# A change to a kernel

A Trainium2 kernel in Tile for eight cores. Each change is traced through the code before it is run; then its result is given, and at the end why.

## The inputs

From the reference program:

~~~python
kernel_name = 'mk_adj_preln_d2_adj_r2_ae166f'
~~~

The reference program's inputs, by name, type and shape, before any split over the cores:

~~~text
x: bfloat16 [1354, 512]
adj: bfloat16 [1354, 1354]
L0_gnn_W1: bfloat16 [512, 64]
L0_gnn_W2: bfloat16 [64, 64]
L0_gnn_W3: bfloat16 [512, 64]
L0_gnn_U1_0: bfloat16 [512, 512]
L0_gnn_U1_1: bfloat16 [512, 512]
L0_gnn_U2_0: bfloat16 [512, 512]
L0_gnn_U2_1: bfloat16 [512, 512]
L0_gnn_gamma: bfloat16 [512]
L0_gnn_beta: bfloat16 [512]
~~~

## The kernel

This version passes the check below.

~~~python
from contextlib import ExitStack
from collections import deque
from itertools import chain
import numpy as np
import concourse.bass as bass
import concourse.tile as tile
from concourse import mybir
from concourse.masks import make_identity
N = 1354
D = 512
DA = 64
C = 8
R = 170
S = 176
H = 88
H1 = R - H
NQ = C * S
KC = 11
L7 = N - 7 * R
NB = R - 128
BR = 3 * NB
BF = mybir.dt.bfloat16
F32 = mybir.dt.float32
I32 = mybir.dt.int32
ALU = mybir.AluOpType
ACT = mybir.ActivationFunctionType
AX = mybir.AxisListType
GROUPS = [list(range(8))]
P_TOP = 0.9
EPS = 1e-5
T_LO = 14490
NBIT = 11
HD = D // 2
PE_STEP = 1.35
ACT_STEP = 0.7
SIDE = 1.0 + 2.0**-10
UNIT = 1 << 16
def input_shard_spec():
    return {}
def kernel(tc, ins, outs):
    nc = tc.nc
    out = outs[0]
    x, adj = ins["x"], ins["adj"]
    W1, W2, W3 = ins["L0_gnn_W1"], ins["L0_gnn_W2"], ins["L0_gnn_W3"]
    U10, U11 = ins["L0_gnn_U1_0"], ins["L0_gnn_U1_1"]
    U20, U21 = ins["L0_gnn_U2_0"], ins["L0_gnn_U2_1"]
    gamma, beta = ins["L0_gnn_gamma"], ins["L0_gnn_beta"]
    pid = nc.sync.partition_id()
    why = "the index is below 8, so the rows stay inside the tensor"
    off = nc.s_assert_within(pid * R, min_val=0, max_val=7 * R, skip_runtime_bounds_check_because=why)
    off2 = nc.s_assert_within(
        pid * R + (L7 - ((pid + 1) // C) * (R - L7)), min_val=L7, max_val=N - (R - L7),
        skip_runtime_bounds_check_because=why,
    )
    row_ok = np.ones((C, 2, H), np.float32)
    row_ok[:, 1, H1:] = 0.0
    row_ok[7, 1, L7 - H :] = 0.0
    row_ok_t = nc.inline_tensor(row_ok.transpose(0, 2, 1).reshape(C * H, 2).copy(), name="row_ok")
    ET = mybir.EngineType
    with (
        tc.sbuf_pool(name="sb", bufs=1) as sb,
        tc.psum_pool(name="ps", bufs=1) as ps,
        tc.manual_schedule(engines={ET.PE, ET.Activation, ET.DVE, ET.Pool}),
    ):
        nc.scalar.preload_act_table_set("natural_log_exp_and_others")
        xm = sb.tile([H, 2, D], BF, name="xm")
        nc.gpsimd.memset(xm[64:H, 1, :], 0.0)
        def alloc_kt(nm):
            kt = sb.tile([DA + 1, NQ + 128], BF, name="kt" + nm)
            return kt, kt[0:DA, 0:NQ].rearrange("k (a r j) -> k a r j", a=2, r=C)
        def opened(dst, sems=1):
            stack = ExitStack()
            cc = stack.enter_context(tc.collective(replica_groups=GROUPS, shared_outs=[dst], sems=sems))
            return stack, cc
        kts = [alloc_kt("0"), alloc_kt("1")]
        kt_open = opened(kts[0][1])
        ident = sb.tile([128, 128], BF, name="ident")
        make_identity(nc, ident[:])
        identf = sb.tile([128, 128], F32, name="identf")
        make_identity(nc, identf[:])
        def own_rows(dst, src, width, eng):
            eng.dma_start(dst[:, 0, 0:width], src[bass.ds(off, H), :])
            eng.dma_start(dst[0 : L7 - H, 1, 0:width], src[bass.ds(off + H, L7 - H), :])
            eng.dma_start(dst[L7 - H : H1, 1, 0:width], src[bass.ds(off2, R - L7), :])
        own_rows(xm, x, D, nc.sync)
        w13 = sb.tile([128, 4, 128], BF, name="w13")
        nc.scalar.dma_start(w13[:, :, 0:DA], W3.rearrange("(c p) k -> p c k", p=128))
        nc.scalar.dma_start(w13[:, :, DA:128], W1.rearrange("(c p) k -> p c k", p=128))
        w2 = sb.tile([128, DA], BF, name="w2")
        nc.scalar.dma_start(w2[DA:128, :], W2[:, :])
        raw = sb.tile([H, 2, 8 * R], BF, name="raw")
        nc.gpsimd.memset(raw[:, :, N : 8 * R], 0.0)
        nc.gpsimd.memset(raw[64:H, 1, :], 0.0)
        own_rows(raw, adj, N, nc.sync)
        rok = sb.tile([H, 2], F32, name="rok")
        nc.sync.dma_start(rok[:], row_ok_t[bass.ds(pid * H, H), :])
        epst = sb.tile([128, 1], F32, name="epst")
        nc.vector.memset(epst[:], EPS)
        ones = sb.tile([128, 128], BF, name="ones")
        nc.vector.memset(ones[:], 1.0)
        onef = sb.tile([128, 1], F32, name="onef")
        nc.vector.memset(onef[:], 1.0)
        onesf = sb.tile([H, 128], F32, name="onesf")
        nc.gpsimd.memset(onesf[:], 1.0)
        def big(dt=F32):
            return ps.tile([128, 3, 512 if dt is F32 else 1024], dt, name="big", tag="big")
        def two():
            return ps.tile([128, 2, 512], F32, name="two", tag="two")
        def one(shape=(128, 512), dt=F32, tag="one", bufs=2):
            return ps.tile(list(shape), dt, name=tag, tag=tag, bufs=bufs)
        def tiny(shape):
            return one(shape, F32, "lb", 1)
        def rstd_of(rstd, mv):
            nc.scalar.activation(rstd, mv, ACT.Ln, bias=epst[0:H])
            nc.scalar.activation(rstd, rstd, ACT.Exp, scale=-0.5)
        def stats(mv, st, src):
            nc.vector.bn_stats(st, src)
            nc.vector.bn_aggr(mv, st)
        def aug(nm):
            kt = kts[int(nm)][0]
            nc.gpsimd.memset(kt[0:DA, NQ:], 0.0)
            nc.gpsimd.memset(kt[DA : DA + 1, 0:NQ], 0.0)
            v = kt[DA : DA + 1, 704:NQ].rearrange("p (r j) -> p r j", r=C)
            nc.gpsimd.memset(v[:, :, H1:H], -1e30)
            nc.gpsimd.memset(v[:, 7, L7 - H : H], -1e30)
            nc.gpsimd.memset(kt[DA : DA + 1, NQ:], -1e30)
            qt = sb.tile([DA + 1, S], BF, name="qt" + nm)
            nc.gpsimd.memset(qt[DA : DA + 1, :], 1.0)
            qb = sb.tile([DA + 1, 3, BR], BF, name="qb" + nm)
            nc.gpsimd.memset(qb[:], 0.0)
            for q in range(3):
                nc.gpsimd.memset(qb[DA : DA + 1, q, q * NB : (q + 1) * NB], 1.0)
            return kt, qt, qb
        att_in = [aug("0")]
        hg = sb.tile([H, 2, 640], BF, name="hg")
        hn = sb.tile([H, D], BF, name="hn")
        h = hg[:, :, 0:D]
        st0 = sb.tile([H, 2, 6], F32, name="st0")
        mv0 = sb.tile([H, 2, 2], F32, name="mv0")
        rstd0 = sb.tile([H, 2], F32, name="rstd0")
        nb0 = sb.tile([H, 1], F32, name="nb0")
        for a in range(2):
            stats(mv0[:, a, :], st0[:, a, :], xm[:, a, :])
        rstd_of(rstd0[:], mv0[:, :, 1])
        nc.vector.tensor_scalar(nb0[:], mv0[:, 1, 0:1], rstd0[:, 1:2], -1.0, op0=ALU.mult, op1=ALU.mult)
        nc.vector.tensor_scalar(
            hn[:], xm[:, 0, :], mv0[:, 0, 0:1], rstd0[:, 0:1], op0=ALU.subtract, op1=ALU.mult
        )
        nc.scalar.activation(hg[:, 1, 0:D], xm[:, 1, :], ACT.Relu, bias=nb0[:], scale=rstd0[:, 1:2])
        nc.vector.tensor_scalar_max(hg[:, 0, 0:D], hn[:], 0.0)
        def transpose_own(dst, src, engs):
            for c2 in range(2):
                pt = one((128, 2, 2, 128), BF)
                for a in range(2):
                    for cc in range(2):
                        c = c2 * 2 + cc
                        nc.tensor.transpose(
                            pt[:, cc, a, 0:H], src[:, a, c * 128 : (c + 1) * 128], ident[0:H, 0:H]
                        )
                engs[c2](
                    dst[:, c2 * 2 : c2 * 2 + 2, :].rearrange("p c (a i) -> p c a i", a=2),
                    pt[:, :, :, 0:H],
                )
        hT = sb.tile([128, 4, S], BF, name="hT")
        transpose_own(hT, hg, (nc.scalar.copy, nc.vector.tensor_copy))
        pq = one()
        for c in range(4):
            nc.tensor.matmul(pq[:, 0:S], w13[:, c, :], hT[:, c, :], start=c == 0, stop=c == 3)
        kq = sb.tile([128, S], BF, name="kq")
        nc.vector.tensor_copy(kq[0:DA, :], pq[0:DA, 0:S])
        def gather(dst, src, pat, **kw):
            with tc.collective(replica_groups=GROUPS, shared_outs=[dst], sems=1) as cc:
                (recv,) = cc.sems
                cc.remote_dma_broadcast_einops(dst, src, remote_sem=recv, **pat, **kw)
                cc.wait_inc(recv, 16, acquire=[dst])
        def gather_rows(dst, src):
            with tc.collective(replica_groups=GROUPS, shared_outs=[dst[:]], sems=2) as cc:
                for a in range(2):
                    da = dst[a * 64 : (a + 1) * 64]
                    cc.remote_dma_broadcast_einops(
                        da, src[:, a, :], remote_sem=cc.sems[a],
                        repeat="R (x c) f -> S (R x) c f", sizes={"c": KC},
                    )
                for a in range(2):
                    cc.wait_inc(cc.sems[a], 16, acquire=[dst[a * 64 : (a + 1) * 64]])
        def gather_kt(opened_, dst, src):
            stack, cc = opened_
            (recv,) = cc.sems
            cc.remote_dma_broadcast_einops(
                dst, src, remote_sem=recv, repeat="R k (a j) -> S k a R j", sizes={"a": 2}
            )
            cc.wait_inc(recv, 16, acquire=[dst])
            stack.close()
        gather_kt(kt_open, kts[0][1], kq[0:DA, :])
        nc.scalar.copy(kq[DA:128, :], pq[DA:128, 0:S])
        blk = sb.tile([128, 3, NB], F32, name="blk")
        for q in range(3):
            nc.vector.tensor_tensor(blk[:, q, :], identf[:, 0:NB], identf[:, NB : 2 * NB], ALU.add)
            nc.vector.tensor_tensor(blk[:, q, :], blk[:, q, :], identf[:, 2 * NB : BR], ALU.add)
        blk2 = blk[0:BR].rearrange("p a b -> p (a b)")
        def set_qb(qt, qb, eng):
            for q in range(3):
                eng(qb[0:DA, q, q * NB : (q + 1) * NB], qt[0:DA, 128:R])
        adjm = sb.tile([H, 2, NQ], BF, name="adjm")
        gap = adjm[:, :, 704:NQ].rearrange("p a (r j) -> p a r j", r=C)
        for a2 in range(2):
            nc.gpsimd.memset(gap[:, a2, :, H1:H], 0.0)
        for a2 in range(2):
            rv = raw[:, a2, :].rearrange("p (r i) -> p r i", r=C)
            for a, (j0, w) in enumerate(((0, H), (H, H1))):
                nc.vector.tensor_scalar(
                    adjm[:, a2, a * 704 : (a + 1) * 704].rearrange("p (r j) -> p r j", r=C)[:, :, 0:w],
                    rv[:, :, j0 : j0 + w], rok[:, a2 : a2 + 1], None, op0=ALU.mult,
                )
        rs = sb.tile([H, 2, 2], F32, name="rs")
        mT = sb.tile([128, KC, S], BF, name="mT")
        pq2 = one()
        nc.tensor.matmul(pq2[0:DA, 0:S], w2[DA:128, :], kq[DA:128, :], start=True, stop=True)
        nc.scalar.copy(att_in[0][1][0:DA, :], pq2[0:DA, 0:S])
        set_qb(att_in[0][1], att_in[0][2], nc.vector.tensor_copy)
        pn = one((128, 2, 128))
        for a in range(2):
            for c in range(4):
                nc.tensor.matmul(
                    pn[0:H, a, 0:DA], hT[:, c, a * H : (a + 1) * H], w13[:, c, 0:DA],
                    start=c == 0, stop=c == 3,
                )
            nc.tensor.matmul(
                pn[0:H, a, DA:128], kq[DA:128, a * H : (a + 1) * H], w2[DA:128, :],
                start=True, stop=True,
            )
        nc.scalar.copy(hg[:, :, D:640], pn[0:H, :, :])
        for a in range(2):
            nc.scalar.activation(
                mT[0:H].rearrange("p c i -> p (c i)")[:, 0:NQ], adjm[:, a, :], ACT.Copy,
                accum_out=rs[:, 0, a : a + 1],
            )
        adjc = sb.tile([128, KC, S], BF, name="adjc")
        with tc.collective(replica_groups=GROUPS, shared_outs=[adjc[:]], sems=4) as cc:
            for a2 in range(2):
                for a in range(2):
                    cc.remote_dma_broadcast_einops(
                        adjc[a2 * 64 : (a2 + 1) * 64, :, a * H : (a + 1) * H],
                        adjm[:, a2, a * 704 : (a + 1) * 704],
                        remote_sem=cc.sems[2 * a2 + a],
                        rearrange="R (x c) (S j) -> S (R x) c j", sizes={"c": KC},
                    )
            for a2 in range(2):
                for a in range(2):
                    cc.wait_inc(
                        cc.sems[2 * a2 + a], 16,
                        acquire=[adjc[a2 * 64 : (a2 + 1) * 64, :, a * H : (a + 1) * H]],
                    )
        HG = sb.tile([128, KC, 640], BF, name="HG", tag="HG")
        gather_rows(HG, hg)
        u10, u11, u20, u21 = [
            sb.tile([128, 4, D], BF, name=nm) for nm in ("u10", "u11", "u20", "u21")
        ]
        gam = sb.tile([H, D], BF, name="gam")
        bet = sb.tile([H, D], BF, name="bet")
        def load_late():
            for t, u in ((u10, U10), (u11, U11), (u21, U21), (u20, U20)):
                nc.scalar.dma_start(t[:], u.rearrange("(c p) k -> p c k", p=128))
            nc.scalar.dma_start(gam[:], gamma[:].partition_broadcast(H))
            nc.scalar.dma_start(bet[:], beta[:].partition_broadcast(H))
        adjT = sb.tile([128, KC, S], BF, name="adjT")
        s2 = sb.tile([128, KC, S], BF, name="s2")
        SF = sb.tile([128, KC, 2, C, H], BF, name="SF")
        SFv = SF[:].rearrange("p c a r (x b) -> p c (a r x) b", x=8)
        def adjacency():
            for c4 in range(0, KC, 4):
                n = min(4, KC - c4)
                item, pt = yield from hold("one", lambda: one((128, 4, 256), BF))
                for q in range(n):
                    for a in range(2):
                        nc.tensor.transpose(
                            pt[:, q, a * H : (a + 1) * H], adjm[:, a, c4 + q : NQ : KC], ident[0:H, 0:H]
                        )
                later(item, 0.65, lambda c4=c4, n=n, pt=pt: nc.scalar.copy(
                    adjT[:, c4 : c4 + n, :], pt[:, 0:n, 0:S]
                ))
                yield 0.35
            yield from until(item)
        def gather_sf():
            with tc.collective(replica_groups=GROUPS, shared_outs=[SF[:]], sems=2) as cc:
                for a in range(2):
                    cc.remote_dma_broadcast_einops(
                        SF[:, :, a], s2[:, :, a * H : (a + 1) * H], remote_sem=cc.sems[a],
                        repeat="R p c i -> S p c R i",
                    )
                for a in range(2):
                    cc.wait_inc(cc.sems[a], 16, acquire=[SF[:, :, a]])
        att_in.append(aug("1"))
        evq = deque()
        closing = []
        spare = [None]
        def warm(n):
            for _ in range(n):
                nc.tensor.matmul(spare[0][:, 0, :], ident[:], HG[:, 0, 0:512], start=True, stop=True)
        rings = {"one": (2, []), "two": (1, []), "spare": (1, [])}
        def hold(tag, alloc):
            n, ring = rings[tag]
            while (len(ring) >= n and not ring[-n][0]) or (closing and tag == "one"):
                yield None
            item = [False, 0.0, None]
            ring.append(item)
            return item, alloc()
        def later(item, cost, fn):
            item[1], item[2] = cost, fn
            evq.append(item)
        def until(item):
            while not item[0]:
                yield None
        def evacuate(budget):
            while evq and budget > 0.0:
                item = evq.popleft()
                budget -= item[1]
                item[2]()
                item[0] = True
        step = [0]
        def from_step(k):
            while step[0] < k:
                yield None
        def settle():
            evacuate(1e9)
        ea = sb.tile([128, NQ], BF, name="ea")
        fa = sb.tile([128, NQ], BF, name="fa")
        eb = sb.tile([BR, 512], BF, name="eb")
        fb = sb.tile([BR, 512], BF, name="fb")
        eT = sb.tile([128, KC, S], BF, name="eT")
        nc.gpsimd.memset(eT[:, :, R:S], 1.0)
        tT = sb.tile([128, S], BF, name="tT")
        nc.gpsimd.memset(tT[:, R:S], 1.0)
        def keep_warm(rhs, n):
            if n <= 0:
                return
            pw = big()[:, 0, :]
            for _ in range(n):
                nc.tensor.matmul(pw, ident[0 : rhs.shape[0], :], rhs, start=True, stop=True)
        def e_transposed():
            for c0 in (0, 6):
                n = min(6, KC - c0)
                item, pt = yield from hold("one", lambda: one((128, 1024), BF))
                for c in range(c0, c0 + n):
                    nc.tensor.transpose(
                        pt[:, (c - c0) * 128 : (c - c0 + 1) * 128], ea[:, c:NQ:KC], ident[:]
                    )
                later(item, 0.7, lambda c0=c0, n=n, pt=pt: nc.scalar.copy(
                    eT[:, c0 : c0 + n, 0:128], pt[:, 0 : n * 128].rearrange("p (c f) -> p c f", c=n)
                ))
                yield 0.4
            item, pt = yield from hold("one", lambda: one((128, 4, 128), BF))
            for cl in range(4):
                nc.tensor.transpose(
                    pt[:, cl, 0:BR], eb[:, cl * 128 : (cl + 1) * 128], ident[0:BR, 0:BR]
                )
            def copies():
                nc.scalar.copy(
                    eT[:, 0:8, 128:R].rearrange("p (s c) r -> p c s r", s=2),
                    pt[:, :, 0 : 2 * NB].rearrange("p c (s r) -> p c s r", s=2),
                )
                nc.scalar.copy(eT[:, 8:11, 128:R], pt[:, 0:3, 2 * NB : BR])
            later(item, 0.7, copies)
            yield 0.25
        fs = sb.tile([128, NQ], BF, name="fs")
        def attention(idx, works, mid=None):
            kt, qt, qb = att_in[idx]
            nm = str(idx)
            cth = sb.tile([128, 2], F32, name="cth" + nm)
            nth = sb.tile([128, 1], F32, name="nth" + nm)
            w0 = sb.tile([128, 1], F32, name="w0" + nm)
            cnt = sb.tile([128, 1], F32, name="cnt" + nm)
            half = 1 << 7
            t2 = sb.tile([128, 3], I32, name="t2" + nm)
            tm = sb.tile([128, 3], I32, name="tm" + nm)
            t_first = T_LO + (1 << (NBIT - 1))
            nc.vector.memset(t2[:, 0:1], (t_first - half) * UNIT)
            nc.vector.memset(t2[:, 1:3], t_first * UNIT)
            thf, taf, tbf = [t2[:, i : i + 1].bitcast(F32) for i in range(3)]
            mass = sb.tile([128, 2], F32, name="mass" + nm)
            g2 = sb.tile([128, 3], F32, name="g2" + nm)
            nc.vector.memset(g2[:], 0.0)
            la = big()
            for g, (c0, w) in enumerate(((0, 512), (512, 512), (1024, 384))):
                nc.tensor.matmul(la[:, g, 0:w], qt[:, 0:128], kt[:, c0 : c0 + w], start=True, stop=True)
            lb = one((128, 512), F32, "lb", 1)
            for q in range(3):
                for cl in range(4):
                    c = 4 * q + cl
                    col = kt[:, c:NQ:KC] if c < KC else kt[:, NQ : NQ + 128]
                    nc.tensor.matmul(
                        lb[0:BR, cl * 128 : (cl + 1) * 128], qb[:, q, :], col,
                        start=q == 0 and cl == 0, stop=q == 2, skip_group_check=True,
                    )
            late = mid() if mid else None
            laf = la[:].rearrange("p g f -> p (g f)")[:, 0:NQ]
            m = sb.tile([128, 8], F32, name="m" + nm)
            for g, w in enumerate((512, 512, 384)):
                nc.vector.reduce_max(m[:, 4 + g : 5 + g], la[:, g, 0:w], axis=AX.X)
            nc.vector.reduce_max(m[:, 0:1], m[:, 4:7], axis=AX.X)
            nc.vector.tensor_scalar(m[:, 1:2], m[:, 0:1], -1.0, None, op0=ALU.mult)
            z = sb.tile([128, 2], F32, name="z" + nm)
            nc.scalar.activation(ea[:], laf, ACT.Exp, bias=m[:, 1:2], accum_out=z[:, 0:1])
            nc.vector.reduce_max(m[0:BR, 2:3], lb[0:BR, :], axis=AX.X)
            if late:
                late()
            pm = one()
            nc.tensor.transpose(pm[0:1, 0:BR], m[0:BR, 2:3], identf[0:BR, 0:BR])
            mrow = sb.tile([1, 3, NB], F32, name="mrow" + nm)
            nc.vector.reduce_max(
                mrow[:, 0, :], pm[0:1, 0:BR].rearrange("p (s r) -> p r s", s=3), axis=AX.X
            )
            if idx:
                for _ in range(3):
                    nc.tensor.matmul(pm[:, 128:512], ident[:], HG[:, 0, 0:384], start=True, stop=True)
            nc.vector.tensor_copy(mrow[:, 1:3, :], mrow[:, 0:1, :].broadcast_to([1, 2, NB]))
            pm2 = one()
            nc.tensor.matmul(
                pm2[0:BR, 0:1], mrow[:].rearrange("p a b -> p (a b)"), onef[0:1, :], start=True, stop=True
            )
            nc.scalar.mul(m[0:BR, 3:4], pm2[0:BR, 0:1], -1.0)
            if idx:
                for _ in range(4):
                    nc.tensor.matmul(pm2[:, 128:512], ident[:], HG[:, 0, 0:384], start=True, stop=True)
            nc.scalar.activation(
                eb[:], lb[0:BR, :], ACT.Exp, bias=m[0:BR, 3:4], accum_out=z[0:BR, 1:2]
            )
            def scan_a():
                nc.vector.scalar_tensor_tensor(
                    fa[:], ea[:], taf, ea[:], op0=ALU.is_ge, op1=ALU.mult, accum_out=mass[:, 0:1]
                )
            def scan_b():
                nc.vector.scalar_tensor_tensor(
                    fb[:], eb[:], tbf[0:BR], eb[:], op0=ALU.is_ge, op1=ALU.mult,
                    accum_out=mass[0:BR, 1:2],
                )
            def max_a():
                nc.vector.tensor_scalar(
                    fa[:], ea[:], taf, w0[:], op0=ALU.max, op1=ALU.add, accum_out=mass[:, 0:1]
                )
            def sign_a():
                nc.scalar.activation(fs[:], ea[:], ACT.Sign, bias=taf, scale=-SIDE, accum_out=cnt[:])
            main, fill = works
            spare[0] = big()
            closing.clear()
            for k in range(NBIT):
                s = 1 << (NBIT - 1 - k)
                step[0] = idx * NBIT + k
                if k == 0:
                    scan_a()
                    nc.vector.tensor_scalar(cth[:, 0:1], z[:, 0:1], P_TOP, None, op0=ALU.mult)
                    nc.vector.tensor_scalar(nth[:], z[:, 0:1], -P_TOP, None, op0=ALU.mult)
                    pz = tiny((128, 1))
                    nc.tensor.matmul(pz[0:BR], blk2, z[0:BR, 1:2], start=True, stop=True)
                    scan_b()
                    nc.vector.tensor_scalar(cth[0:BR, 1:2], pz[0:BR], P_TOP, None, op0=ALU.mult)
                else:
                    sign_a()
                    nc.vector.scalar_tensor_tensor(
                        w0[:], taf, -NQ / 2.0, nth[:], op0=ALU.mult, op1=ALU.add
                    )
                    scan_b()
                    nc.vector.tensor_scalar(
                        tm[:], t2[:], float(((s >> 1) - s) * UNIT), None, op0=ALU.add
                    )
                    max_a()
                    evacuate(ACT_STEP)
                pb = tiny((128, 1))
                nc.tensor.matmul(pb[0:BR], blk2, mass[0:BR, 1:2], start=True, stop=True)
                if k == 0:
                    nc.vector.tensor_scalar(
                        tm[:], t2[:], float(((s >> 1) - s) * UNIT), None, op0=ALU.add
                    )
                nc.vector.tensor_scalar(g2[0:BR, 2:3], pb[0:BR], cth[0:BR, 1:2], None, op0=ALU.is_ge)
                if k == 0:
                    nc.vector.tensor_scalar(
                        g2[:, 0:2], mass[:, 0:1].broadcast_to([128, 2]), cth[:, 0:1], None, op0=ALU.is_ge
                    )
                else:
                    nc.vector.scalar_tensor_tensor(
                        g2[:, 0:2], cnt[:].broadcast_to([128, 2]), thf,
                        mass[:, 0:1].broadcast_to([128, 2]), op0=ALU.mult, op1=ALU.is_le,
                    )
                nc.vector.scalar_tensor_tensor(
                    t2[:], g2[:], float(s * UNIT), tm[:], op0=ALU.mult, op1=ALU.add
                )
                if k == 0 and idx == 0:
                    load_late()
                if k == NBIT - 3:
                    closing.append(k)
                spent, cols = 0.0, 0
                while k < NBIT - 1 and spent < PE_STEP:
                    w = next(main, None)
                    if w is None:
                        w = next(fill, None)
                    if w is None:
                        break
                    spent += w
                    cols += int(w / 0.43 * 1024)
                n_idle = max(0, -(-(2300 - cols) // 512))
                warm(min(n_idle, (1, 2, 5)[k] if k < 3 and idx == 0 else 2 * k + 2))
            settle()
            closing.clear()
            if idx:
                for w in main:
                    if w is None:
                        settle()
                settle()
            dga = sb.tile([128, 128], BF, name="dga" + nm)
            dgb = sb.tile([NB, NB], BF, name="dgb" + nm)
            nc.vector.tensor_scalar(dga[:], ident[:], taf, None, op0=ALU.mult)
            pT = one()
            nc.tensor.matmul(pT[:, 0:128], ones[:], dga[:], start=True, stop=True)
            nc.vector.tensor_scalar(dgb[:], ident[0:NB, 0:NB], tbf[0:NB], None, op0=ALU.mult)
            nc.tensor.matmul(pT[:, 128:R], ones[0:NB, :], dgb[:], start=True, stop=True)
            nc.vector.tensor_copy(tT[:, 0:R], pT[:, 0:R])
            keep_warm(HG[:, 0, 0:512], 4)
        def masked(each):
            def ge(c0, n):
                nc.vector.tensor_tensor(
                    mT[:, c0 : c0 + n, :], eT[:, c0 : c0 + n, :],
                    tT[:].unsqueeze(1).broadcast_to([128, n, S]), ALU.is_ge,
                )
            def mul(eng, c0, n):
                eng.tensor_tensor(
                    mT[:, c0 : c0 + n, :], mT[:, c0 : c0 + n, :], eT[:, c0 : c0 + n, :], ALU.mult
                )
            ge(0, 3)
            ge(8, 3)
            mul(nc.gpsimd, 8, 3)
            mul(nc.vector, 0, 3)
            each(0, 3)
            ge(3, 3)
            ge(6, 2)
            mul(nc.vector, 3, 3)
            each(3, 3)
            mul(nc.vector, 6, 2)
            each(8, 3)
            each(6, 2)
        def rowmm(dst, lt, rhs, extra):
            for c in range(KC):
                for a in range(2):
                    nc.tensor.matmul(
                        dst[0:H, a, :], lt[:, c, a * H : (a + 1) * H], rhs(c), start=c == 0, stop=False
                    )
                yield 0.43
            for a in range(2):
                nc.tensor.matmul(dst[0:H, a, :], ident[0:H, 0:H], extra[:, a, :], start=False, stop=True)
            yield 0.43
        def proj(dst, lts, start=True, stop=True):
            n = 4 * len(lts)
            i = 0
            for lt, u in lts:
                for c in range(4):
                    for a in range(2):
                        nc.tensor.matmul(
                            dst[0:H, a, :], lt[:, c, a * H : (a + 1) * H], u[:, c, :],
                            start=start and i == 0, stop=stop and i == n - 1,
                        )
                    i += 1
                    yield 0.43
        dr = sb.tile([H, 2], F32, name="dr")
        deg = sb.tile([H, 2], F32, name="deg")
        pos = sb.tile([H, 2], F32, name="pos")
        dinv = sb.tile([H, 2], F32, name="dinv")
        DI = sb.tile([128, KC, 1], F32, name="DI")
        xk = sb.tile([128, KC, S], BF, name="xk")
        ident2 = sb.tile([128, 128], BF, name="ident2")
        xf = sb.tile([H, 2, D], BF, name="xf")
        xfT = sb.tile([128, 4, S], BF, name="xfT")
        c1 = sb.tile([H, 2, D], BF, name="c1")
        C1 = sb.tile([128, KC, D], BF, name="C1", tag="C1")
        PT = sb.tile([128, KC, S], BF, name="PT")
        xb = sb.tile([H, 2, D], F32, name="xb")
        xaT = sb.tile([128, 4, S], BF, name="xaT")
        v1 = sb.tile([H, 2, D], BF, name="v1")
        V1 = sb.tile([128, KC, D], BF, name="V1")
        rb = sb.tile([H, 2, D], BF, name="rb")
        base = sb.tile([H, 2, D], BF, name="base")
        tail = []
        def pprime(cjs):
            for i0 in range(0, len(cjs), 2):
                js = cjs[i0 : i0 + 2]
                n = len(js)
                if tail:
                    if tail[0] % 3 == 1:
                        tail.append(big())
                    pp, item = tail[-1][:, (tail[0] - 1) % 3, :], [False, 0.0, None]
                    tail[0] += 1
                else:
                    item, pp = yield from hold("one", one)
                for q, cj in enumerate(js):
                    for ck in range(KC):
                        nc.tensor.matmul(
                            pp[:, q * S : (q + 1) * S], SFv[:, ck, :, cj], xk[:, ck, :],
                            start=ck == 0, stop=False,
                        )
                        if ck == 5:
                            yield 0.45
                    nc.tensor.matmul(
                        pp[:, q * S : (q + 1) * S], ident2[:], xk[:, cj, :], start=False, stop=True
                    )
                    if q == n - 1:
                        later(item, 0.45, lambda js=js, n=n, pp=pp: nc.scalar.activation(
                            PT[:, js[0] : js[0] + n, :],
                            pp[:, 0 : n * S].rearrange("p (c i) -> p c i", c=n), ACT.Copy, scale=0.5,
                        ))
                    yield 0.45
        rdr = sb.tile([128, S], F32, name="rdr")
        ddr = sb.tile([H, 2, H], F32, name="ddr")
        def work0():
            yield from adjacency()
            nc.gpsimd.tensor_scalar(dr[:], rs[:, 0, :], 1.0, 1e-12, op0=ALU.add, op1=ALU.max)
            nc.vector.reciprocal(dr[:], dr[:])
            for a in range(2):
                nc.gpsimd.tensor_scalar(
                    ddr[:, a, :], identf[0:H, 0:H], dr[:, a : a + 1], 1.0, op0=ALU.mult, op1=ALU.mult
                )
            yield from from_step(3)
            item, prs = yield from hold("one", one)
            for a in range(2):
                nc.tensor.matmul(
                    prs[:, S + a * H : S + (a + 1) * H], onesf[0:H, :], ddr[:, a, :], start=True, stop=True
                )
            for c in range(KC):
                nc.tensor.matmul(prs[:, 0:S], ones[:], adjc[:, c, :], start=c == 0, stop=c == KC - 1)
            junk = sb.tile([H, H], F32, name="junk")
            def degrees():
                nc.scalar.copy(rdr[:], prs[:, S : 2 * S])
                for a in range(2):
                    nc.vector.scalar_tensor_tensor(
                        junk[:], prs[0:H, a * H : (a + 1) * H], 1.0, ident[0:H, 0:H],
                        op0=ALU.mult, op1=ALU.mult, accum_out=rs[:, 1, a : a + 1],
                    )
                nc.gpsimd.tensor_tensor(deg[:], rs[:, 0, :], rs[:, 1, :], ALU.add)
                nc.gpsimd.tensor_scalar(deg[:], deg[:], 0.5, 1.0, op0=ALU.mult, op1=ALU.add)
                nc.gpsimd.tensor_scalar(pos[:], deg[:], 0.0, 1.0, op0=ALU.is_gt, op1=ALU.mult)
                nc.gpsimd.tensor_scalar(deg[:], deg[:], 1e-18, 1.0, op0=ALU.max, op1=ALU.mult)
                nc.gpsimd.tensor_scalar(ident2[:], ident[:], 2.0, 1.0, op0=ALU.mult, op1=ALU.mult)
                nc.gpsimd.tensor_tensor(s2[:], adjT[:], adjc[:], ALU.add)
            def inverse_root():
                nc.scalar.activation(dinv[:], deg[:], ACT.Ln)
                nc.scalar.activation(dinv[:], dinv[:], ACT.Exp, scale=-0.5)
                nc.gpsimd.tensor_tensor(dinv[:], dinv[:], pos[:], ALU.mult)
            later(item, 0.7, degrees)
            root = [False, 0.7, inverse_root]
            evq.append(root)
            yield 0.9
            it2, pr = yield from hold("two", two)
            for c in range(KC):
                for d in range(4):
                    nc.tensor.matmul(
                        pr[:, d // 2, (d % 2) * S : (d % 2 + 1) * S], HG[:, c, d * 128 : (d + 1) * 128],
                        adjT[:, c, :], start=c == 0 and d % 2 == 0, stop=False, skip_group_check=True,
                    )
                yield 0.3
            for d in range(4):
                for a in range(2):
                    o0 = (d % 2) * S + a * H
                    nc.tensor.matmul(
                        pr[:, d // 2, o0 : o0 + H], h[:, a, d * 128 : (d + 1) * 128], ident[0:H, 0:H],
                        start=False, stop=a == 1, skip_group_check=True,
                    )
            def xf_out(b):
                nc.vector.tensor_tensor(
                    xfT[:, 2 * b : 2 * b + 2, :], pr[:, b, 0 : 2 * S].rearrange("p (c i) -> p c i", c=2),
                    rdr[:].unsqueeze(1).broadcast_to([128, 2, S]), ALU.mult,
                )
            evq.append([False, 0.4, lambda: xf_out(0)])
            later(it2, 0.4, lambda: xf_out(1))
            yield 0.3
            yield from until(root)
            gather_rows(DI, dinv[:].unsqueeze(2))
            nc.gpsimd.tensor_tensor(xk[:], adjT[:], DI[:].broadcast_to([128, KC, S]), ALU.mult)
            it3, _ = yield from hold("spare", lambda: None)
            pc = spare[0][:, 1:3, :]
            pj = proj(pc, [(hT, u10), (xfT, u11)])
            for _ in range(4):
                yield next(pj)
            yield from until(it2)
            yield from pj
            evq.append([False, 0.5, lambda: nc.scalar.copy(c1[:, 0, :], pc[0:H, 0, :])])
            later(it3, 0.5, lambda: nc.scalar.copy(c1[:, 1, :], pc[0:H, 1, :]))
            yield from until(it3)
            gather_rows(C1, c1)
            for a in range(2):
                nc.gpsimd.tensor_tensor(xb[:, a, :], xm[:, a, :], bet[:], ALU.add)
        pgen = chain(from_step(NBIT + 4), pprime(list(range(KC))))
        rest = work0()
        attention(0, (rest, chain(e_transposed(), pgen)))
        kt1_open = opened(kts[1][1])
        RB = sb.tile([128, S], F32, name="RB")
        pk = one()
        pr_ = one()
        def k1_part(c0, n):
            for c in range(c0, c0 + n):
                nc.tensor.matmul(pr_[:, 0:S], ones[:], mT[:, c, :], start=c == 0, stop=c == 7)
                nc.tensor.matmul(
                    pk[:, 0:S], HG[:, c, D:640], mT[:, c, :], start=c == 0, stop=c == 7
                )
        masked(k1_part)
        nc.scalar.activation(RB[:], pr_[:, 0:S], ACT.Ln)
        nc.scalar.activation(RB[:], RB[:], ACT.Exp, scale=-1.0)
        k1 = sb.tile([DA, S], BF, name="k1")
        nc.vector.tensor_tensor(k1[:], pk[0:DA, 0:S], RB[0:DA, :], ALU.mult)
        gather_kt(kt1_open, kts[1][1], k1[:])
        nc.vector.tensor_tensor(att_in[1][1][0:DA, :], pk[DA:128, 0:S], RB[DA:128, :], ALU.mult)
        set_qb(att_in[1][1], att_in[1][2], nc.vector.tensor_copy)
        def xa_part(d):
            px = one()
            for c in range(KC):
                nc.tensor.matmul(
                    px[:, 0:S], HG[:, c, d * 128 : (d + 1) * 128], mT[:, c, :],
                    start=c == 0, stop=c == KC - 1,
                )
            return lambda: nc.vector.tensor_tensor(xaT[:, d, :], px[:, 0:S], RB[:], ALU.mult)
        for d in range(3):
            xa_part(d)()
        def work1():
            gather_sf()
            item, pv = yield from hold("two", two)
            yield from proj(pv, [(xaT, u21)])
            evq.append([False, 0.5, lambda: nc.scalar.copy(v1[:, 0, :], pv[0:H, 0, :])])
            later(item, 0.5, lambda: nc.scalar.copy(v1[:, 1, :], pv[0:H, 1, :]))
            it2, _ = yield from hold("spare", lambda: None)
            pr2 = spare[0][:, 1:3, :]
            yield from rowmm(pr2, adjT, lambda c: C1[:, c, :], c1)
            evq.append([False, 0.5, lambda: nc.scalar.activation(
                rb[:, 0, :], pr2[0:H, 0, :], ACT.Copy, scale=dr[:, 0:1]
            )])
            later(it2, 0.5, lambda: nc.scalar.activation(
                rb[:, 1, :], pr2[0:H, 1, :], ACT.Copy, scale=dr[:, 1:2]
            ))
            yield from until(item)
            gather_rows(V1, v1)
            yield from until(it2)
            item, pz0 = yield from hold("two", two)
            for a in range(2):
                nc.tensor.matmul(pz0[0:H, a, :], ident[0:H, 0:H], h[:, a, :], start=True, stop=False)
            yield 0.45
            yield from proj(pz0, [(xaT, u20)], False, False)
            for a in range(2):
                nc.tensor.matmul(pz0[0:H, a, :], ident[0:H, 0:H], rb[:, a, :], start=False, stop=True)
            yield 0.45
            evq.append([False, 0.5, lambda: nc.scalar.copy(base[:, 0, :], pz0[0:H, 0, :])])
            later(item, 0.5, lambda: nc.scalar.copy(base[:, 1, :], pz0[0:H, 1, :]))
            yield from until(item)
        attention(1, (chain(rest, work1()), chain(e_transposed(), pgen)), lambda: xa_part(3))
        G2 = sb.tile([128, KC, D], BF, name="G2", tag="C1")
        g_stack, g_cc = opened(G2[:], 3)
        pz1 = two()
        prw = one()
        def z_half(a, c):
            for hd in range(2):
                f = slice(hd * HD, (hd + 1) * HD)
                nc.tensor.matmul(
                    pz1[0:H, a, f], mT[:, c, a * H : (a + 1) * H], V1[:, c, f],
                    start=c == 0 and hd == 0, stop=False, skip_group_check=True,
                )
        Z_ORDER = (0, 1, 2, 3, 4, 5, 8, 9, 10, 6, 7)
        def row_sums(a, cs):
            for c in cs:
                nc.tensor.matmul(
                    prw[:, a * H : (a + 1) * H], ones[:], mT[:, c, a * H : (a + 1) * H],
                    start=c == 0, stop=c == 7,
                )
        def z_part(c0, n):
            row_sums(0, range(c0, c0 + n))
            for c in range(c0, c0 + n):
                z_half(0, c)
        masked(z_part)
        dsum = sb.tile([H, 2, H], BF, name="dsum")
        rsum = sb.tile([H, 2, 2], F32, name="rsum")
        y0 = sb.tile([H, 2, D], F32, name="y0")
        x1 = sb.tile([H, 2, D], F32, name="x1")
        g2 = sb.tile([H, 2, D], BF, name="g2")
        st = sb.tile([H, 4, 6], F32, name="st")
        mv = sb.tile([H, 4, 2], F32, name="mv")
        rstd = sb.tile([H, 4], F32, name="rstd")
        sc = sb.tile([H, 2, 2], F32, name="sc")
        def norm_rows(a):
            nc.vector.scalar_tensor_tensor(
                dsum[:, a, :], prw[0:H, a * H : (a + 1) * H], 1.0, ident[0:H, 0:H],
                op0=ALU.mult, op1=ALU.mult, accum_out=rsum[:, a, 0:1],
            )
            nc.vector.tensor_scalar(
                rsum[:, a, 1:2], rsum[:, a, 0:1], rsum[:, a, 0:1], EPS, op0=ALU.mult, op1=ALU.mult
            )
            nc.tensor.matmul(
                pz1[0:H, a, :], dsum[:, a, :], base[:, a, :], start=False, stop=True, skip_group_check=True
            )
        def ln_in(a):
            stats(mv[:, a, :], st[:, a, :], pz1[0:H, a, :])
            nc.scalar.activation(rstd[:, a : a + 1], mv[:, a, 1:2], ACT.Ln, bias=rsum[:, a, 1:2])
            nc.scalar.activation(rstd[:, a : a + 1], rstd[:, a : a + 1], ACT.Exp, scale=-0.5)
            nc.vector.scalar_tensor_tensor(
                y0[:, a, :], pz1[0:H, a, :], mv[:, a, 0:1], gam[:], op0=ALU.subtract, op1=ALU.mult
            )
        def ln_out(a):
            nc.vector.scalar_tensor_tensor(
                x1[:, a, :], y0[:, a, :], rstd[:, a : a + 1], xb[:, a, :], op0=ALU.mult, op1=ALU.add
            )
            stats(mv[:, 2 + a, :], st[:, 2 + a, :], x1[:, a, :])
            rstd_of(rstd[:, 2 + a : 3 + a], mv[:, 2 + a, 1:2])
        def scales(a):
            nc.vector.tensor_tensor(sc[:, a, 0:1], rstd[:, 2 + a : 3 + a], dinv[:, a : a + 1], ALU.mult)
            nc.vector.tensor_scalar(
                sc[:, a, 1:2], mv[:, 2 + a, 0:1], sc[:, a, 0:1], -1.0, op0=ALU.mult, op1=ALU.mult
            )
        def send(i, a, f0, f1):
            g_cc.remote_dma_broadcast_einops(
                G2[a * 64 : (a + 1) * 64, :, f0:f1], g2[:, a, f0:f1], remote_sem=g_cc.sems[i],
                repeat="R (x c) f -> S (R x) c f", sizes={"c": KC},
            )
        norm_rows(0)
        ln_in(0)
        row_sums(1, Z_ORDER)
        for c in Z_ORDER:
            z_half(1, c)
        norm_rows(1)
        tail.append(1)
        def p_pairs(n):
            got = len(evq) + n
            while len(evq) < got and next(pgen, False) is not False:
                pass
        p_pairs(3)
        ln_out(0)
        ln_in(1)
        scales(0)
        nc.scalar.activation(g2[:, 0, :], x1[:, 0, :], ACT.Relu, bias=sc[:, 0, 1:2], scale=sc[:, 0, 0:1])
        evacuate(0.1)
        ln_out(1)
        scales(1)
        nc.scalar.activation(
            g2[:, 1, 0:HD], x1[:, 1, 0:HD], ACT.Relu, bias=sc[:, 1, 1:2], scale=sc[:, 1, 0:1]
        )
        nc.vector.tensor_scalar(
            hn[:, HD:D], x1[:, 1, HD:D], sc[:, 1, 0:1], sc[:, 1, 1:2], op0=ALU.mult, op1=ALU.add
        )
        nc.vector.tensor_scalar_max(g2[:, 1, HD:D], hn[:, HD:D], 0.0)
        send(0, 0, 0, D)
        send(1, 1, 0, HD)
        send(2, 1, HD, D)
        g_cc.wait_inc(g_cc.sems[0], 16, acquire=[G2[0:64]])
        g_cc.wait_inc(g_cc.sems[1], 16, acquire=[G2[64:128, :, 0:HD]])
        g_cc.wait_inc(g_cc.sems[2], 16, acquire=[G2[64:128, :, HD:D]])
        g_stack.close()
        settle()
        while next(pgen, False) is not False:
            settle()
        settle()
        keep_warm(g2[:, 1, :], 4)
        o = sb.tile([H, 2, 2, HD], BF, name="o")
        O = sb.tile([H, 2, 2, C, HD], BF, name="O", tag="HG")
        o_stack, o_cc = opened(O[:], 4)
        pieces = [(hd, a) for hd in range(2) for a in range(2)]
        def piece(i):
            hd, a = pieces[i]
            py = one()
            for c in range(KC):
                nc.tensor.matmul(
                    py[0:H, 0:HD], PT[:, c, a * H : (a + 1) * H], G2[:, c, hd * HD : (hd + 1) * HD],
                    start=c == 0, stop=c == KC - 1,
                )
            nc.vector.tensor_tensor(
                o[:, hd, a, :], py[0:H, 0:HD], x1[:, a, hd * HD : (hd + 1) * HD], ALU.add
            )
            o_cc.remote_dma_broadcast_einops(
                O[:, hd, a], o[:, hd, a, :], remote_sem=o_cc.sems[i], repeat="R p f -> S p R f"
            )
        def landed(i):
            hd, a = pieces[i]
            o_cc.wait_inc(o_cc.sems[i], 16, acquire=[O[:, hd, a]])
            w, w7 = ((H, H), (H1, L7 - H))[a]
            f = slice(hd * HD, (hd + 1) * HD)
            nc.sync.dma_start(
                out[0 : 7 * R, f].rearrange("(r i) d -> i r d", r=7)[a * H : a * H + w],
                O[0:w, hd, a, 0:7, :],
            )
            nc.scalar.dma_start(out[7 * R + a * H : 7 * R + a * H + w7, f], O[0:w7, hd, a, 7, :])
        piece(0)
        piece(1)
        landed(0)
        piece(2)
        landed(1)
        piece(3)
        landed(2)
        landed(3)
        o_stack.close()
~~~

## The check

Each version is built for the chip and then run in the instruction-level simulator with its race detector on. The run must end, and the outputs must be finite and agree with the reference within bounds. A version can fail by a data race, a semaphore race, a deadlock, NaN or inf, wrong values, a read of memory that it has not written, or a refusal by the build. The simulator fills memory that was never written with NaN and refuses most reads of bytes that still belong to an earlier tile. Tile gives a tile its slot at its first write; tiles of one tag take their slots in the order in which the code first writes them, while other ready work may be reordered; a deadlock over slots is found when the kernel is built.

## Change 1, to the kernel above

~~~diff
--- before.py
+++ after.py
@@ -32,7 +32,7 @@
 NBIT = 11
 HD = D // 2
 PE_STEP = 1.35
-ACT_STEP = 0.7
+ACT_STEP = 1.0
 SIDE = 1.0 + 2.0**-10
 UNIT = 1 << 16
 def input_shard_spec():
@@ -291,6 +291,9 @@
                 for a in range(2):
                     cc.wait_inc(cc.sems[a], 16, acquire=[SF[:, :, a]])
         att_in.append(aug("1"))
+        dr = sb.tile([H, 2], F32, name="dr")
+        rdr = sb.tile([128, S], F32, name="rdr")
+        ddr = sb.tile([H, 2, H], F32, name="ddr")
         evq = deque()
         closing = []
         spare = [None]
@@ -312,7 +315,9 @@
             while not item[0]:
                 yield None
         def evacuate(budget):
-            while evq and budget > 0.0:
+            first = True
+            while evq and (first or evq[0][1] <= budget):
+                first = False
                 item = evq.popleft()
                 budget -= item[1]
                 item[2]()
@@ -441,6 +446,7 @@
             def sign_a():
                 nc.scalar.activation(fs[:], ea[:], ACT.Sign, bias=taf, scale=-SIDE, accum_out=cnt[:])
             main, fill = works
+            et = e_transposed()
             spare[0] = big()
             closing.clear()
             for k in range(NBIT):
@@ -452,6 +458,13 @@
                     nc.vector.tensor_scalar(nth[:], z[:, 0:1], -P_TOP, None, op0=ALU.mult)
                     pz = tiny((128, 1))
                     nc.tensor.matmul(pz[0:BR], blk2, z[0:BR, 1:2], start=True, stop=True)
+                    if idx == 0:
+                        nc.vector.tensor_scalar(dr[:], rs[:, 0, :], 1.0, 1e-12, op0=ALU.add, op1=ALU.max)
+                        nc.vector.reciprocal(dr[:], dr[:])
+                        for a in range(2):
+                            nc.vector.tensor_scalar(
+                                ddr[:, a, :], identf[0:H, 0:H], dr[:, a : a + 1], None, op0=ALU.mult
+                            )
                     scan_b()
                     nc.vector.tensor_scalar(cth[0:BR, 1:2], pz[0:BR], P_TOP, None, op0=ALU.mult)
                 else:
@@ -489,6 +502,10 @@
                 if k == NBIT - 3:
                     closing.append(k)
                 spent, cols = 0.0, 0
+                if k > 0:
+                    w = next(et, None) or 0.0
+                    spent += w
+                    cols += int(w / 0.43 * 1024)
                 while k < NBIT - 1 and spent < PE_STEP:
                     w = next(main, None)
                     if w is None:
@@ -497,15 +514,16 @@
                         break
                     spent += w
                     cols += int(w / 0.43 * 1024)
-                n_idle = max(0, -(-(2300 - cols) // 512))
+                n_idle = max(0, -(-(2600 - cols) // 512))
                 warm(min(n_idle, (1, 2, 5)[k] if k < 3 and idx == 0 else 2 * k + 2))
             settle()
             closing.clear()
-            if idx:
-                for w in main:
-                    if w is None:
-                        settle()
+            for w in et:
                 settle()
+            for w in main:
+                if w is None:
+                    settle()
+            settle()
             dga = sb.tile([128, 128], BF, name="dga" + nm)
             dgb = sb.tile([NB, NB], BF, name="dgb" + nm)
             nc.vector.tensor_scalar(dga[:], ident[:], taf, None, op0=ALU.mult)
@@ -559,7 +577,6 @@
                         )
                     i += 1
                     yield 0.43
-        dr = sb.tile([H, 2], F32, name="dr")
         deg = sb.tile([H, 2], F32, name="deg")
         pos = sb.tile([H, 2], F32, name="pos")
         dinv = sb.tile([H, 2], F32, name="dinv")
@@ -606,16 +623,8 @@
                             pp[:, 0 : n * S].rearrange("p (c i) -> p c i", c=n), ACT.Copy, scale=0.5,
                         ))
                     yield 0.45
-        rdr = sb.tile([128, S], F32, name="rdr")
-        ddr = sb.tile([H, 2, H], F32, name="ddr")
         def work0():
             yield from adjacency()
-            nc.gpsimd.tensor_scalar(dr[:], rs[:, 0, :], 1.0, 1e-12, op0=ALU.add, op1=ALU.max)
-            nc.vector.reciprocal(dr[:], dr[:])
-            for a in range(2):
-                nc.gpsimd.tensor_scalar(
-                    ddr[:, a, :], identf[0:H, 0:H], dr[:, a : a + 1], 1.0, op0=ALU.mult, op1=ALU.mult
-                )
             yield from from_step(3)
             item, prs = yield from hold("one", one)
             for a in range(2):
@@ -687,7 +696,7 @@
                 nc.gpsimd.tensor_tensor(xb[:, a, :], xm[:, a, :], bet[:], ALU.add)
         pgen = chain(from_step(NBIT + 4), pprime(list(range(KC))))
         rest = work0()
-        attention(0, (rest, chain(e_transposed(), pgen)))
+        attention(0, (rest, pgen))
         kt1_open = opened(kts[1][1])
         RB = sb.tile([128, S], F32, name="RB")
         pk = one()
@@ -745,7 +754,7 @@
             evq.append([False, 0.5, lambda: nc.scalar.copy(base[:, 0, :], pz0[0:H, 0, :])])
             later(item, 0.5, lambda: nc.scalar.copy(base[:, 1, :], pz0[0:H, 1, :]))
             yield from until(item)
-        attention(1, (chain(rest, work1()), chain(e_transposed(), pgen)), lambda: xa_part(3))
+        attention(1, (chain(rest, work1()), pgen), lambda: xa_part(3))
         G2 = sb.tile([128, KC, D], BF, name="G2", tag="C1")
         g_stack, g_cc = opened(G2[:], 3)
         pz1 = two()
~~~

### Trace

1. Hunks in order.
 - `ACT_STEP` 0.7 → 1.0, the budget of `evacuate`.
 - Tiles `dr` (H×2 fp32), `rdr` (128×176 fp32) and `ddr` (H×2×88 fp32) are allocated earlier under the same names.
 - `evacuate` runs the first queued item, then only items whose cost fits the remaining budget.
 - `attention` builds its own `et = e_transposed()` (PSUM tag "one", writes `eT`).
 - At `k == 0`, `idx == 0`, VectorE computes `dr` and `ddr`. The GpSimd version in `work0` goes.
 - For `k > 0`, one `next(et)` per step precedes main/fill.
 - The idle-warm constant is 2600 instead of 2300.
 - After the loop, `et` is drained and `main` is drained for both indices.
 - `fill` becomes `pgen` alone in both calls.

2. New operands. `nc.vector.tensor_scalar(dr[:], rs[:, 0, :], 1.0, 1e-12, ...)` reads fp32 SBUF and writes fp32 SBUF. `rs[:, 0, a]` was written by the two `ACT.Copy` activations with `accum_out=rs[:, 0, a : a + 1]`, before `attention(0)`. `ddr` takes `identf[0:H, 0:H]` with the [H,1] pointer `dr[:, a : a + 1]`, and all of them start at partition 0. The Trainium skill's VectorE page says a same-engine read-after-write needs a semaphore. These operands are ordinary tile accesses, and the engine list given to `manual_schedule` fixes order rather than removing Tile's dependency waits. So `dr` → `reciprocal` → `ddr` is ordered. The names are closure variables of `kernel`, bound before `attention` is called. Legal.

3. Could `ddr` be read before it is written? Its reader is the `onesf`/`ddr` matmul in `work0`, after `from_step(3)`. The writer runs at step 0. `dr` is read again only by the `rb` activations in `work1`. `rdr` is written in `degrees` and read in `xf_out`, queued later in the same FIFO. All closed. No new bytes are allocated, so space is unchanged.

4. Attention 0, tag "one" (two slots).
 k=0: adjacency takes i0 and i1 (0.35 each); the third `hold` yields None, since `ring[-2]` is i0. `pgen` yields None (`from_step(15)`), break.
 k=1: `evacuate(1.0)` runs i0 (0.65); 0.65 > 0.35 stops. `et` sees `ring[-2]`=i0 done and takes e0. Main waits on i1.
 k=2: i1 runs; `et` takes e1. k=3: e0 runs; `et` takes e2. k=4: e1 runs; `et` ends, and main takes i2.
 k=5: e2 runs. k=6: i2 runs.
 Every alloc follows the queued read of the tile two back, and its first write comes directly after `hold`. No slot waits on a later instruction.

5. Rest of attention 0. k=6: `until(item)` passes, so all `adjT` copies have been issued. `prs` is taken (`ring[-2]`=e2 done), `degrees` and `root` are queued, 0.9; then "two" gives `pr`, c=0 and 1.
 k=7: `degrees` runs (0.7), root does not fit 0.3; c=2..6.
 k=8: root runs; c=7..10 and the final block, `xf_out` queued.
 k=9: both `xf_out` run (0.4, then 0.4 ≤ 0.6). `until(root)` passes, DI is gathered and `xk` computed, then "spare" is taken and four `proj` yields go out.
 k=10: no work. `settle()`.

6. Does the new drain for `idx == 0` end? `closing.clear()` precedes it. `for w in et` finds it exhausted. `for w in main` continues `pj`, queues the `c1` copies, yields None at `until(it3)`, and `settle()` sets the flag. Then come `gather_rows(C1, c1)` and `xb`, and the generator ends. `from_step(3)` is met with `step[0]`=10. Finite.

7. Does the drain write a dead "big" tile? `pc = spare[0][:, 1:3, :]` is attention 0's own `big()`. The drain ends before `keep_warm` allocates the next `big()`, so the copies of `pc` precede that slot's reuse. Warm matmuls use bank 0 of the tile, `pc` banks 1 and 2. No accumulation group shares a bank with another. Closed by the position of `keep_warm` after the drain.

8. Inputs of the work now issued in attention 0: `u10`, `u11`, `bet` come from `load_late()` at k=0. The C1 gather now definitely precedes `kt1_open = opened(...)`; it sits in its own `with` and holds its own semaphores. The G2 tile of tag "C1" comes after C1's last reader, `rowmm` in `work1`. No semaphore pairing changed.

9. Is `eT` overwritten too soon in attention 1? The last readers of attention 0 are in `masked(k1_part)` on VectorE and GpSimd, issued earlier, and the `eT` copies are tracked against them. `ea` and `eb` are final before the loop, as scans write `fa`, `fb`, `fs`. So transposing early gives the same values.

10. Attention 1.
 k=0: `rest` is exhausted; `gather_sf`, `pv`, four proj yields.
 k=1: et chunk 0 (0.4), `v1` queued, "spare" ring done, rowmm c0..2.
 k=2: e0 runs; chunk 1; c3..5. k=3: both `v1` copies (0.5, then 0.5 ≤ 0.5); chunk 2; c6..8.
 k=4: e1 runs; c9, c10 and extra; `rb` queued; V1 gathered; main None. `pgen` at step 15 passes and takes a "one" (`ring[-2]`=e1), 0.45.
 k=5: e2 runs; pair 1 finishes with three yields.
 k=6: both `rb`; `pz0`. k=7: pair 1's copy; `base` queued; pair 2 starts, two yields.
 k=8: closing is set; both `base` copies; pair 2 finishes; the next `hold` yields None. k=9: pair 2's copy.

11. Could `pgen` be left mid-tile holding a "one", so that `pT` or `et` starves? At k=8 it finishes pair 2 and then stops on `closing`. Should the rounding of 0.45·3 against 1.35 give one extra yield at k=5, pair 2 only finishes sooner. `et` ended at k=3. Not reached.

12. Tail. `pgen` is suspended inside `hold`, so pair 3 takes a "one". By then `prw` has been read by `norm_rows(1)`, and the other slot is free. Pairs 4 and 5 use `big` slices 0 and 1, pair 6 slice 2 of the same tile (`tail[0]`=3, no new alloc). `evacuate(0.1)` runs exactly one item under both rules, so pair 3 is read before `py` needs slots; `settle` reads the rest before `keep_warm` reuses `big`. All 11 columns of `PT` are written before `piece`.

13. Warm count: `min(n_idle, ...)` with n_idle ≥ 0 only changes dummy matmuls into bank 0 of the live `spare[0]`. `HG` is already gathered.

14. Weighing: no fault was found. The riskiest new access is the drained `proj` into `spare[0]` and its `c1` copies at the end of attention 0, closed by the drain standing before `keep_warm`'s `big()`. A residual risk lies in collective internals that are not printed. The forecast is a pass.

Verdict before the run: it passes the check (chance of passing: 88 in 100).

### Result

The version passed the check.

## Why change 1 passed

A near version deadlocked:

~~~text
concourse.bass_interp.DeadlockException: Deadlock detected!
Tile big_653 (needed by I-654, InstMatmult from kernel.py::344) is waiting for a slot of tag 'big' (without tag= or offset=, a tile's tag is its name) of pool 'ps' (bufs=1); all of that tag's slots are held by big_347.
If the tiles on a line above must be live at the same time, raise bufs= for their tag or give some of them another tag.
Core 0, ins I-655, InstMatmult from kernel.py::344 deadlocked waiting for instruction I-654, InstMatmult from kernel.py::344 to start in instruction I-655
[cut]
~~~

From that version to this one:

~~~diff
--- before.py
+++ after.py
@@ -521,9 +521,8 @@
             for w in et:
                 settle()
-            if idx:
-                for w in main:
-                    if w is None:
-                        settle()
-                settle()
+            for w in main:
+                if w is None:
+                    settle()
+            settle()
             dga = sb.tile([128, 128], BF, name="dga" + nm)
             dgb = sb.tile([NB, NB], BF, name="dgb" + nm)
~~~

The easiest place to break is the single `big` slot. In attention 0, `work0` fixes `pc = spare[0][:, 1:3, :]`, a view of that attention's tile. The `next(et)` that now precedes main in each step and the new `evacuate` leave `proj` at four of its eight yields after k=9, and k=10 takes no main work. `keep_warm` then calls `big()` at the end of `attention`.

The near version drained `main` only under `if idx:`. The rest of `pj` and the `c1` copies would then be issued in attention 1, still on the old tile, behind a matmul that needs its slot. The message fits: `big_653` waits, the slot is "held by big_347", and I-654 and I-655 share line 344, which, counted from the hunk that starts at line 315, is the matmul in the loop of `keep_warm`. That is a cycle found while building, so no program results.

Here `for w in main:` with `settle()` runs for both indices. It issues the last matmuls and both `c1` copies before that `big()`. The deciding rule, from the message and the code, is that a slot is freed only after all accesses to its tile have been issued and done.

The starting kernel needed no drain: by its own counts, `proj` ended at k=7 and the `c1` copies ran at k=9.

On a chip. No chip run of this version is shown, and a pass in the simulator leaves that open.

The trace in hindsight. The forecast was right. Steps 5 to 7 decided it: four `proj` yields at k=9, a finite drain, and the drain placed before `keep_warm`. A recount of both attentions gives the same schedule, including pair 2 finishing at k=8 and pair 6 in slice 2 of the tail tile.

Step 2 rested on a guess about `manual_schedule`, that it "fixes order rather than removing Tile's dependency waits". The pass settles that for the simulator only. Step 14 left the collective internals as a doubt, and the same run found no fault in them. The trace did not work out that the starting kernel finished `work0` by k=9 without the drain.

To carry over. When a change alters the pace of generator work that holds a view of a bufs=1 tile, recount how far the generator gets before the next tile of that tag is first written, and check that the rest is drained before that write.
